# A change to a kernel

A Trainium2 kernel in raw Bass. Each change is traced through the code before it is run; then its result is given, and at the end why.

## The inputs

The reference program's inputs, by name, type and shape:

~~~text
L0_attn_x: float32 [4, 512, 256]
L0_attn_wq_codes: float32 [256, 2048]
L0_attn_wq_scales: float32 [8, 2048]
L0_attn_bq: float32 [2048]
L0_attn_wk_codes: float32 [256, 2048]
L0_attn_wk_scales: float32 [8, 2048]
L0_attn_bk: float32 [2048]
L0_attn_wv_codes: float32 [256, 2048]
L0_attn_wv_scales: float32 [8, 2048]
L0_attn_bv: float32 [2048]
L0_attn_wo_codes: float32 [2048, 256]
L0_attn_wo_scales: float32 [64, 256]
L0_attn_bo: float32 [256]
L0_ffn_router_w: float32 [64, 256]
L0_ffn_router_bias: float32 [64]
L0_ffn_gate_w: float32 [64, 64, 256]
L0_ffn_up_w: float32 [64, 64, 256]
L0_ffn_down_w: float32 [64, 256, 64]
L0_ffn_sh_gate_w: float32 [2, 256, 256]
L0_ffn_sh_up_w: float32 [2, 256, 256]
L0_ffn_sh_down_w: float32 [2, 256, 256]
~~~

## The kernel

This version passes the check below. Parts that the changes do not touch are left out, as marked.

~~~python
from contextlib import ExitStack
import numpy as np
import concourse.bass as bass
from concourse import mybir
F32 = mybir.dt.float32
F32R = mybir.dt.float32r
I32 = mybir.dt.int32
BF16 = mybir.dt.bfloat16
F16 = mybir.dt.float16
ACT = mybir.ActivationFunctionType
ALU = mybir.AluOpType
X = mybir.AxisListType.X
# ... lines 13 to 29 left out
H = 16
B = 4
# ... lines 32 to 34 left out
U = H * B
# ... lines 36 to 72 left out
def pair_of(u):
    return u // (2 * B)
def batch_of(u):
    return (u % (2 * B)) // 2
def head_of(u):
    return 2 * pair_of(u) + u % 2
# ... lines 79 to 82 left out
def macaron_layer(nc, a, out):
    rows = nc.dram_tensor("rows", (N, ROW), F32).ap()
    zrows = [nc.dram_tensor(f"zrows{n}", (K * N + NG * P, D), F32).ap() for n in range(2)]
    with ExitStack() as ctx:
# ... lines 87 to 229 left out
        def _(pe):
            def turn(C):
                pe.wait_ge(q["xn_ready"], C + 1)
                if C == 0:
                    pe.wait_ge(q["consts"], 2)
                elif C == 4:
                    pe.wait_ge(q["y_sb"], NG)
                elif 5 <= C < 8:
                    pe.wait_ge(q["q_lo"], 2 * (C - 4))
                    pe.wait_ge(q["k_lo"], 2 * (C - 4))
                elif C == 8:
                    pe.wait_ge(q["q_lo"], U)
                    pe.wait_ge(q["k_lo"], U)
                elif C > 8:
                    pe.wait_ge(q["sh_done"], C - 4)
                for h in range(2):
                    if 0 < C < 4:
                        pe.wait_ge(q["lo_done"], 2 * (C - 1) + h + 1)
                    for t in range(2):
                        for d in range(DC):
                            ins = pe.transpose(turn_bank(C)[h][:, d * 2 * P + t * P:d * 2 * P + (t + 1) * P],
                                               xn_of(C)[:, 2 * h + t, d * P:(d + 1) * P], ident[:])
                    ins.then_inc(q["xt_turned"], 1)
            def router(C):
                c = chunk_of(C)
                pe.wait_ge(q["lo_done"], 2 * C + 2)
                if C == 0:
                    pe.wait_ge(q["p_lo"], 1)
                if 2 <= C < 4:
                    pe.wait_ge(q["sh_done"], c - 1)
                for d in range(DC):
                    for k, u in enumerate(xT):
                        ins = pe.matmul(rl[c % 2][:], rw[:, d, :], u[:, d, (C % NCH) * CH:(C % NCH + 1) * CH],
                                        start=(d == 0 and k == 0), stop=(d == DC - 1 and k == 1))
                ins.then_inc(q["lgT_done"], 1)
            def logits(C):
                c = chunk_of(C)
                pe.wait_ge(q["lgT_sb"], c + 1)
                pe.wait_ge(q["pick_ready"], 1)
                for t in range(4):
                    ins = pe.matmul(rl[c % 2][:, t * E:(t + 1) * E], lgT[:, t * P:(t + 1) * P], pick[:], start=True, stop=True)
                ins.then_inc(q["lg_done"], 1)
            def gate_up(n):
# ... lines 273 to 275 left out
                elif n == 16:
                    pe.wait_ge(q["exp_done"], 4 * U)
                elif n == 17:
                    pe.wait_ge(q["v_sum"], U)
# ... lines 280 to 298 left out
            def down(c):
# ... lines 300 to 305 left out
                elif c == NCH:
                    pe.wait_ge(q["o_lo"], U)
                    pe.wait_ge(q["ax_added"], 2 * U)
# ... lines 309 to 381 left out
            def project(bank, n, u):
                b0, h = batch_of(u) * S, u % 2
                for d in range(DC):
                    ins = mm3(pe, bank[:], [t[:, 2 * n + d, h * HD:(h + 1) * HD] for t in w[pair_of(u) % 2]],
                              [t[:, d, b0:b0 + S] for t in xT], d == 0, d == DC - 1)
                return ins
            def queries(u):
                if u % (2 * B) == 0:
                    pe.wait_ge(q["aw_ready"], 4 * pair_of(u) + 1)
                if u < 2 * B:
                    pe.wait_ge(q["lo_done"], 2 * (4 + batch_of(u)) + 2)
                if u > 0:
                    pe.wait_ge(q["q_lo"], u)
                project(b_p0, 0, u).then_inc(q["q_done"], 1)
            def keys_of(u):
                if u % (2 * B) == 0:
                    pe.wait_ge(q["aw_ready"], 4 * pair_of(u) + 2)
                if u < 2 * B:
                    pe.wait_ge(q["lo_done"], 2 * (4 + batch_of(u)) + 2)
                if u > 0:
                    pe.wait_ge(q["k_lo"], u)
                project(b_p1, 1, u).then_inc(q["k_done"], 1)
            def norm(p):
                pe.wait_ge(q["squared"], p + 1)
                if p == 0:
                    pe.wait_ge(q["hid_ready"], 16)
                    pe.wait_ge(q["consts"], CONSTS + 1)
                else:
                    pe.wait_ge(q["v_sum"], 2 * B * p)
                pe.matmul(b_v[:, 0:2], ones[:], norms[:], start=True, stop=True).then_inc(q["normed"], 1)
            def values(n):
                if n < 2 * B:
                    pe.wait_ge(q["lo_done"], 2 * (4 + batch_of(n)) + 2)
                if n % (2 * B) == 0:
                    pe.wait_ge(q["aw_ready"], 4 * pair_of(n) + 3)
                    pe.wait_ge(q["scale_ready"], pair_of(n) + 1)
                if n > 0:
                    pe.wait_ge(q["v_sum"], n)
                for t in range(2):
                    t0 = batch_of(n) * S + (2 * (n % 2) + t) * P
                    for d in range(DC):
                        ins = mm3(pe, b_v[:, t * D:(t + 1) * D], [u[:, d, t0:t0 + P] for u in xT],
                                  [u[:, 4 + d, :] for u in w[pair_of(n) % 2]], d == 0, d == DC - 1)
                ins.then_inc(q["v_done"], 1)
            def scores(u, i):
                n = 4 * u + i
                if n < 3:
                    pe.wait_ge(q["hid_ready"], (15, 16, 16)[n])
                else:
                    pe.wait_ge(q["exp_done"], n - 2)
                if i == 0:
                    pe.wait_ge(q["q_lo"], u + 1)
                    pe.wait_ge(q["k_lo"], u + 1)
                mm3(pe, b_s[n % 3][:], [t[:, i * P:(i + 1) * P] for t in qT[u % 2]], [t[:] for t in kT[u % 2]],
                    True, True).then_inc(q["s_done"], 1)
            def probs_values(u, kb):
                if kb == 0:
                    for i in range(4):
                        pe.wait_ge(*turned_by(u, i))
                if kb % 2 == 0:
                    pe.wait_ge(q["v_lo"], 2 * (u // 2) + kb // 2 + 1)
                if kb == 0:
                    if u > 0:
                        pe.wait_ge(q["o_lo"], u)
                    else:
                        pe.wait_ge(q["x_added"], 2 * NCH)
                c = (u % 2) * HD
                ins = mm3(pe, b_o[:], [t[:, kb, c:c + HD] for t in v[(u // 2) % 2]], [pT[u % 2][:, 4 * k + kb, :] for k in range(2)],
                          kb == 0, kb == 3)
                ins.then_inc(q["pv_done"], 1)
            def output(u, o):
                if o == 0:
                    pe.wait_ge(q["o_lo"], u + 1)
                if 2 * u + o > 0:
                    pe.wait_ge(q["ax_added"], 2 * u + o)
                for t in range(2):
                    i = 2 * o + t
                    ins = mm3(pe, b_out[:, t * D:(t + 1) * D], [s[:, i * P:(i + 1) * P] for s in oT[u % 2]],
                              [s[:, 6 + u % 2, :] for s in w[pair_of(u) % 2]], True, True)
                ins.then_inc(q["out_done"], 1)
            turn(0)
            turn(1)
            router(0)
            logits(0)
            gate_up(0)
            turn(2)
            router(1)
            logits(1)
            router(2)
            turn(3)
            gate_up(1)
            logits(2)
            router(3)
            gate_up(2)
            logits(3)
# ... lines 477 to 484 left out
            table(0)
            gate_up(7)
            turn_expert(0)
            turn_expert(1)
            expert_in(0)
            expert_in(1)
            gate_up(8)
            turn_expert(2)
            expert_hidden(0)
            turn_expert(3)
            expert_out(0)
            expert_in(2)
            turn_expert(4)
            expert_hidden(1)
            expert_in(3)
            turn_expert(5)
            expert_hidden(2)
            expert_out(1)
            expert_hidden(3)
            expert_in(4)
            expert_in(5)
            expert_out(2)
            expert_hidden(4)
            expert_out(3)
            turn_expert(6)
            expert_in(6)
            turn_expert(7)
            turn_expert(8)
            expert_hidden(5)
            expert_in(7)
            turn_expert(9)
            expert_hidden(6)
            expert_out(4)
            gate_up(9)
            expert_hidden(7)
            expert_out(5)
            expert_in(8)
            expert_out(6)
            expert_in(9)
            turn_expert(10)
            expert_out(7)
            turn_expert(11)
            expert_in(10)
            turn_expert(12)
            expert_hidden(8)
            expert_hidden(9)
            expert_out(8)
            expert_hidden(10)
            expert_in(11)
            expert_in(12)
            expert_out(9)
            turn_expert(13)
            expert_hidden(11)
            expert_out(10)
            turn_expert(14)
            expert_hidden(12)
            expert_in(13)
            expert_out(11)
            turn_expert(15)
            expert_in(14)
            gate_up(10)
            expert_hidden(13)
            expert_out(12)
            expert_in(15)
            expert_out(13)
            expert_hidden(14)
            expert_out(14)
            expert_hidden(15)
            expert_out(15)
            down(1)
            for n in range(11, 14):
                gate_up(n)
            down(2)
            gate_up(14)
            turn(4)
            gate_up(15)
            queries(0)
            keys_of(0)
            down(3)
            norm(0)
# ... lines 565 to 601 stand in the diff
            output(62, 1)
            for kb in range(4):
                probs_values(63, kb)
            output(63, 0)
            output(63, 1)
            turn(10)
            router(10)
            logits(10)
            gate_up(18)
            turn(11)
            gate_up(19)
            router(11)
            logits(11)
            gate_up(20)
            turn_mask(1)
            gate_up(21)
            rank(1)
            gate_up(22)
            down(4)
            candidates(1)
            table(1)
            gate_up(23)
            turn_expert(16)
            turn_expert(17)
            expert_in(16)
            turn_expert(18)
            expert_in(17)
            gate_up(24)
            expert_hidden(16)
            turn_expert(19)
            expert_in(18)
            expert_out(16)
            expert_hidden(17)
            expert_out(17)
            expert_hidden(18)
            turn_expert(20)
            expert_in(19)
            expert_in(20)
            turn_expert(21)
            expert_out(18)
            turn_expert(22)
            expert_hidden(19)
            expert_in(21)
            turn_expert(23)
            expert_in(22)
            expert_hidden(20)
            turn_expert(24)
            expert_out(19)
            turn_expert(25)
            expert_in(23)
            turn_expert(26)
            expert_out(20)
            expert_in(24)
            expert_hidden(21)
            expert_hidden(22)
            expert_in(25)
            expert_out(21)
            expert_hidden(23)
            turn_expert(27)
            expert_out(22)
            expert_hidden(24)
            gate_up(25)
            expert_in(26)
            turn_expert(28)
            turn_expert(29)
            expert_hidden(25)
            expert_out(23)
            expert_hidden(26)
            expert_out(24)
            expert_in(27)
            expert_out(25)
            expert_in(28)
            turn_expert(30)
            expert_hidden(27)
            expert_out(26)
            expert_hidden(28)
            expert_in(29)
            expert_out(27)
            gate_up(26)
            expert_out(28)
# ... lines 682 to 698 left out
        def _(act):
# ... lines 700 to 708 left out
            def normalise(C):
# ... lines 710 to 714 left out
                elif C >= 10:
                    act.wait_ge(q["p_split"], 4 * U)
# ... lines 717 to 726 left out
            def silu(n):
                act.wait_ge(q["gu_done"], n + 1)
                if n in (16, 17):
                    act.wait_ge(*turned_by(U - 1, n - 16))
# ... lines 731 to 733 left out
            def hidden_high(n):
# ... lines 735 to 737 left out
                if n == 16:
                    act.wait_ge(q["pv_done"], 4 * (U - 1))
                act.activation(hT[0][:, n % SM, :], hid[n % 2][:], ACT.Copy).then_inc(q["hhi_done"], 1)
            def logits_out(C):
                c = chunk_of(C)
                act.wait_ge(q["lgT_done"], c + 1)
                if C == 8:
                    act.wait_ge(q["out_done"], 2 * 2 * B * (PAIRS - 1))
# ... lines 746 to 778 left out
            def queries(u):
                act.wait_ge(q["q_done"], u + 1)
                if u == 0:
                    act.wait_ge(q["bq_ready"], 1)
                if u >= 2:
                    act.wait_ge(q["s_done"], 4 * (u - 1))
                h = head_of(u)
                act.activation(qT[u % 2][0][:], b_p0[:], ACT.Identity, bias=bq[:, h:h + 1]).then_inc(q["q_hi"], 1)
            def keys_of(u):
                act.wait_ge(q["k_done"], u + 1)
                if u >= 2:
                    act.wait_ge(q["s_done"], 4 * (u - 1))
                h = head_of(u)
                act.activation(kT[u % 2][0][:], b_p1[:], ACT.Identity, bias=bk[:, h:h + 1]).then_inc(q["k_hi"], 1)
            def values(n):
                g, half = n // 2, n % 2
                act.wait_ge(q["v_sum"], n + 1)
                if g >= 2:
                    act.wait_ge(q["pv_done"], 8 * (g - 1))
                act.activation(v[g % 2][0][:, 2 * half:2 * half + 2, :].rearrange("p t f -> p (t f)"),
                               vs[half][:].rearrange("p t f -> p (t f)"), ACT.Copy).then_inc(q["v_hi"], 1)
            def exps(u, i):
                n = 4 * u + i
                if i == 0 and u >= 2:
                    act.wait_ge(q["rinv_ready"], u - 1)
                if n >= 4:
                    act.wait_ge(q["p_split"], n - 3)
                act.wait_ge(q["nmax_ready"], n + 1)
                act.activation(pr[n % 4][:], b_s[n % 3][:], ACT.Exp, bias=nmax[:, u % 2, i:i + 1], scale=-1.0,
                               accum_out=rsum[:, u % 2, i:i + 1]).then_inc(q["exp_done"], 1)
# ... lines 809 to 814 left out
            def outputs(u):
                p = pair_of(u) % 2
# ... lines 817 to 876 left out
            expert_hidden(1)
            expert_silu(2)
            expert_out(0)
            hidden_high(7)
            gathered(5)
            expert_silu(3)
            expert_hidden(2)
            expert_hidden(3)
            expert_out(1)
            expert_silu(4)
            expert_out(2)
            expert_silu(5)
            expert_hidden(4)
            gathered(6)
            silu(8)
            expert_silu(6)
            gathered(7)
            expert_hidden(5)
            gathered(8)
            expert_out(3)
            expert_out(4)
            expert_hidden(6)
            expert_silu(7)
            expert_hidden(7)
            silu(9)
            expert_silu(8)
            gathered(9)
            expert_out(5)
            expert_out(6)
            gathered(10)
            expert_silu(9)
            gathered(11)
            expert_hidden(8)
            expert_silu(10)
            expert_out(7)
            expert_hidden(9)
            expert_out(8)
            gathered(12)
            expert_silu(11)
            expert_hidden(10)
            expert_silu(12)
            gathered(13)
            expert_out(9)
            expert_hidden(11)
            gathered(14)
            expert_out(10)
            expert_hidden(12)
            expert_silu(13)
            expert_out(11)
            gathered(15)
            expert_hidden(13)
            expert_silu(14)
            expert_out(12)
            expert_out(13)
            expert_silu(15)
            expert_hidden(14)
            expert_out(14)
            expert_hidden(15)
            expert_out(15)
            silu(10)
            hidden_high(8)
            hidden_high(9)
            silu(11)
            hidden_high(10)
            hidden_high(11)
            silu(12)
            silu(13)
            hidden_high(12)
            normalise(4)
            silu(14)
            high(4)
            hidden_high(13)
            hidden_high(14)
            silu(15)
            hidden_high(15)
            squares(0)
            queries(0)
            keys_of(0)
            values(0)
            for u in range(U):
# ... lines 957 to 968 stand in the diff
                if u % (2 * B) == 6 and u < U - 2:
                    squares(pair_of(u) + 1)
                exps(u, 2)
# ... lines 972 to 982 stand in the diff
            normalise(9)
            high(9)
            logits_out(9)
            outputs(62)
            silu(16)
            silu(17)
            normalise(10)
            outputs(63)
            high(10)
            logits_out(10)
            hidden_high(16)
            normalise(11)
            hidden_high(17)
            silu(18)
            high(11)
            hidden_high(18)
            silu(19)
            logits_out(11)
            exp_weights(1)
            silu(20)
            mask_out(1)
            silu(21)
            for n in range(19, 22):
                hidden_high(n)
            silu(22)
            silu(23)
            gathered(16)
            gathered(17)
            expert_silu(16)
            gathered(18)
            expert_silu(17)
            expert_hidden(16)
            expert_out(16)
            expert_silu(18)
            expert_hidden(17)
            gathered(19)
            expert_out(17)
            gathered(20)
            expert_hidden(18)
            gathered(21)
            expert_silu(19)
            expert_silu(20)
            hidden_high(22)
            expert_out(18)
            expert_silu(21)
            gathered(22)
            expert_hidden(19)
            expert_silu(22)
            gathered(23)
            expert_hidden(20)
            gathered(24)
            expert_out(19)
            hidden_high(23)
            silu(24)
            gathered(25)
            expert_out(20)
            gathered(26)
            expert_hidden(21)
            expert_silu(23)
            expert_out(21)
            expert_hidden(22)
            expert_silu(24)
            expert_silu(25)
            expert_hidden(23)
            gathered(27)
            expert_out(22)
            expert_silu(26)
            expert_hidden(24)
            gathered(28)
            silu(25)
            expert_out(23)
            expert_hidden(25)
            expert_out(24)
            expert_silu(27)
            gathered(29)
            expert_hidden(26)
            expert_out(25)
            expert_silu(28)
            expert_hidden(27)
            expert_out(26)
# ... lines 1063 to 1091 left out
        def _(dve):
# ... lines 1093 to 1097 left out
            def statistics(C):
# ... lines 1099 to 1107 left out
                else:
                    dve.wait_ge(q["ax_added"], 2 * (U - 2 * B + 2 * (C - 8) + 2))
# ... lines 1110 to 1116 left out
                dve.tensor_scalar(veps[:, i:i + 4], mv[:, i:i + 4, 1], EPS, None, ALU.add).then_inc(q["veps_ready"], 1)
# ... lines 1118 to 1131 left out
            def picks():
                dve.wait_ge(q["consts"], 2)
                dve.tensor_tensor(pick[:], ident[:, 0:E], ident[:, E:2 * E], ALU.add).then_inc(q["pick_ready"], 1)
# ... lines 1135 to 1139 left out
            def route(C):
# ... lines 1141 to 1146 left out
                own.did(dve.tensor_tensor(lgb[s][:, :, 0:E], lg, rbias[:].unsqueeze(1).broadcast_to([P, 4, E]), ALU.add))
# ... lines 1148 to 1161 left out
            def hidden(n):
                dve.wait_ge(q["sil_done"], n + 1)
                if n in (16, 17):
                    dve.wait_ge(*turned_by(U - 1, n - 14))
# ... lines 1166 to 1168 left out
            def add_shared(c):
                if c == 2 * NCH - 1:
                    dve.wait_ge(q["x_done"], NT + 4)
                for o in range(2):
# ... lines 1173 to 1175 left out
                    dve.scalar_tensor_tensor(out=xs, in0=tb[o][:], scalar=0.5, in1=xs, op0=ALU.mult, op1=ALU.add
                                             ).then_inc(q["x_added"], 1)
            def sum_weights(lap):
                dve.wait_ge(q["masked"], lap + 1)
                own.did(dve.tensor_reduce(esum[:], ex[:], X, ALU.add))
# ... lines 1181 to 1213 left out
            def indices(lap):
                dve.wait_ge(q["tab_done"], lap + 1)
                own.did(dve.tensor_scalar(slot_f[:], rl1[:, 0:NG], -1.0, RANK + 4.0 * N + 3.0, ALU.mult, ALU.add))
# ... lines 1217 to 1221 left out
            def slot_weights(G):
# ... lines 1223 to 1228 left out
                dve.tensor_reduce(ws[:, g:g + 1], wtmp[s][:], X, ALU.add).then_inc(q["ws_ready"], 1)
# ... lines 1230 to 1236 left out
            def combine(I):
# ... lines 1238 to 1243 left out
                own.did(dve.tensor_tensor(zi[:, 0:2 * D], zi[:, 0:2 * D], zi[:, 2 * D:4 * D], ALU.add))
                own.wait()
                own.did(dve.tensor_tensor(zi[:, 0:D], zi[:, 0:D], zi[:, D:2 * D], ALU.add))
                own.wait()
                dve.wait_ge(q["x_added"], 2 * (NCH * lap + i // 4 + 1))
                dve.tensor_tensor(x[:, i, :], x[:, i, :], zi[:, 0:D], ALU.add).then_inc(q["x_done"], 1)
            def queries(u):
                h = head_of(u)
                dve.wait_ge(q["q_hi"], u + 1)
                dve.scalar_tensor_tensor(out=qT[u % 2][1][:], in0=b_p0[:], scalar=bq[:, h:h + 1],
                                         in1=f32(qT[u % 2][0][:]), op0=ALU.add, op1=ALU.subtract).then_inc(q["q_lo"], 1)
            def keys_of(u):
                h = head_of(u)
                dve.wait_ge(q["k_hi"], u + 1)
                dve.scalar_tensor_tensor(out=kT[u % 2][1][:], in0=b_p1[:], scalar=bk[:, h:h + 1],
                                         in1=f32(kT[u % 2][0][:]), op0=ALU.add, op1=ALU.subtract).then_inc(q["k_lo"], 1)
            def scales(p):
                s = p % 2
                dve.wait_ge(q["normed"], p + 1)
                own.did(dve.tensor_reduce(bound[:], b_v[:, 0:2], X, ALU.add))
                own.wait()
                own.did(dve.tensor_single_scalar(halves[:], bound[:].bitcast(I32), ZBITS + 1, ALU.arith_shift_right))
                own.wait()
                own.did(dve.tensor_scalar(v_scale[:, s:s + 1], halves[:], -float(2 ** ZBITS), 203.0 * 2 ** ZBITS, ALU.mult, ALU.add))
                own.did(dve.tensor_scalar(v_undo[:, s:s + 1], halves[:], float(2 ** ZBITS), 51.0 * 2 ** ZBITS, ALU.mult, ALU.add))
                own.wait()
                dve.tensor_scalar(bvb[s][:], bvb[s][:], v_scale[:, s:s + 1].bitcast(F32), None, ALU.mult
                                  ).then_inc(q["scale_ready"], 1)
            def values(n):
                s = pair_of(n) % 2
                dve.wait_ge(q["v_done"], n + 1)
                dve.wait_ge(q["scale_ready"], pair_of(n) + 1)
                if n >= 2:
                    dve.wait_ge(q["v_lo"], n - 1)
                dve.scalar_tensor_tensor(out=vs[n % 2][:], in0=b_v[:].rearrange("p (t f) -> p t f", t=2),
                                         scalar=v_scale[:, s:s + 1].bitcast(F32),
                                         in1=bvb[s][:].unsqueeze(1).broadcast_to([P, 2, 2 * HD]), op0=ALU.mult, op1=ALU.add
                                         ).then_inc(q["v_sum"], 1)
            def maxima(u, i):
                n = 4 * u + i
                dve.wait_ge(q["s_done"], n + 1)
                if n >= 2:
                    dve.wait_ge(q["nmax_ready"], n - 1)
                dve.tensor_scalar(junk[n % 2][:], b_s[n % 3][:], PBITS * float(np.log(2.0)), None, ALU.add, ALU.min,
                                  accum_out=nmax[:, u % 2, i:i + 1]).then_inc(q["nmax_ready"], 1)
            def sums(u):
                if u >= 4:
                    dve.wait_ge(q["ax_added"], 2 * (u - 3))
                dve.wait_ge(q["exp_done"], 4 * u + 4)
                dve.reciprocal(rinv[:, u % 4, :], rsum[:, u % 2, :]).then_inc(q["rinv_ready"], 1)
            def outputs(u):
                p = pair_of(u) % 2
# ... lines 1296 to 1298 left out
            def add(u, o):
                if pair_of(u) == BIASED + 1 and u % 2 == 0:
                    dve.wait_ge(q["bo_added"], batch_of(u) + 1)
                dve.wait_ge(q["out_done"], 2 * u + o + 1)
                for t in range(2):
                    i = 2 * o + t
                    xs = x[:, batch_of(u) * 4 + i, :]
                    ins = dve.scalar_tensor_tensor(out=xs, in0=b_out[:, t * D:(t + 1) * D],
                                                   scalar=rinv[:, u % 4, i:i + 1], in1=xs, op0=ALU.mult, op1=ALU.add)
                ins.then_inc(q["ax_added"], 1)
# ... lines 1309 to 1327 left out
            shift(2)
            picks()
            low_job(1)
            pads()
            low_job(2)
            low(1)
            route(0)
            shift(3)
            low(2)
            route(1)
            low_job(3)
            low(3)
            scale_bias()
            hidden(0)
            route(2)
            hidden(1)
            route(3)
            hidden(2)
            rank_keys(0)
            sum_weights(0)
            hidden(3)
            first_keys(0)
            hidden(4)
            for n in range(1, 4):
                first_keys(n)
            hidden(5)
            top_keys(0)
            indices(0)
            hidden(6)
            hidden(7)
            add_shared(0)
            expert_hidden(0)
            expert_hidden(1)
            slot_weights(0)
            slot_weights(1)
            expert_hidden(2)
            slot_weights(2)
            slot_weights(3)
            for n in range(3, 6):
                expert_hidden(n)
            hidden(8)
            slot_weights(4)
            slot_weights(5)
            expert_hidden(6)
            slot_weights(6)
            slot_weights(7)
            expert_hidden(7)
            slot_weights(8)
            hidden(9)
            expert_hidden(8)
            expert_hidden(9)
            slot_weights(9)
            expert_hidden(10)
            expert_hidden(11)
            slot_weights(10)
            expert_hidden(12)
            for n in range(11, 14):
                slot_weights(n)
            expert_hidden(13)
            expert_hidden(14)
            slot_weights(14)
            slot_weights(15)
            expert_hidden(15)
            add_shared(1)
            hidden(10)
            hidden(11)
            for n in range(0, 4):
                combine(n)
            statistics(4)
            hidden(12)
            shift(4)
            hidden(13)
            add_shared(2)
            low(4)
            hidden(14)
            hidden(15)
            combine(4)
            queries(0)
            scales(0)
            keys_of(0)
# ... lines 1408 to 1420 stand in the diff
                    statistics(5)
                    shift(5)
                maxima(u, 2)
# ... lines 1424 to 1449 stand in the diff
            route(9)
            outputs(62)
            add(62, 0)
            hidden(16)
            add(62, 1)
            hidden(17)
            statistics(10)
            shift(10)
            outputs(63)
            add(63, 0)
            add(63, 1)
            low(10)
            statistics(11)
            shift(11)
            route(10)
            low(11)
            hidden(18)
            route(11)
            hidden(19)
            hidden(20)
            sum_weights(1)
            rank_keys(1)
            for n in range(0, 4):
                first_keys(n)
            hidden(21)
            top_keys(1)
            indices(1)
            add_shared(4)
            hidden(22)
            hidden(23)
            expert_hidden(16)
            for n in range(16, 19):
                slot_weights(n)
            expert_hidden(17)
            for n in range(19, 22):
                slot_weights(n)
            expert_hidden(18)
            slot_weights(22)
            for n in range(19, 23):
                expert_hidden(n)
            for n in range(23, 26):
                slot_weights(n)
            hidden(24)
            expert_hidden(23)
            slot_weights(26)
            expert_hidden(24)
            expert_hidden(25)
            slot_weights(27)
            slot_weights(28)
            expert_hidden(26)
            slot_weights(29)
            hidden(25)
            expert_hidden(27)
            slot_weights(30)
            for n in range(28, 32):
                expert_hidden(n)
            slot_weights(31)
            hidden(26)
            hidden(27)
            add_shared(5)
            combine(16)
            hidden(28)
            combine(17)
            hidden(29)
            combine(18)
            combine(19)
            combine(20)
            add_shared(6)
            combine(21)
            hidden(30)
            combine(22)
            hidden(31)
            for n in range(23, 28):
                combine(n)
            add_shared(7)
        @block.gpsimd
        def _(pool):
            own = Chain(pool, q["consts"])
            def then(ins):
                own.did(ins)
# ... lines 1530 to 1536 left out
            def hidden_low(n):
# ... lines 1538 to 1542 left out
                elif n == 16:
                    pool.wait_ge(q["pv_done"], 4 * U)
# ... lines 1545 to 1576 left out
            def combine(I):
                zi = z[I % ZS]
                pool.wait_ge(z_in[I % ZS], 16 * (I // ZS + 1))
                pool.tensor_tensor(zi[:, 0:2 * D], zi[:, 0:2 * D], zi[:, 2 * D:4 * D], ALU.add).then_inc(q["zp_chain"], 1)
                pool.wait_ge(q["zp_chain"], 2 * (I - 8) + 1)
                pool.tensor_tensor(zi[:, 0:D], zi[:, 0:D], zi[:, D:2 * D], ALU.add).then_inc(q["zp_chain"], 1)
                pool.wait_ge(q["zp_chain"], 2 * (I - 8) + 2)
                pool.wait_ge(q["x_added"], 2 * (I // 4 + 1))
                pool.tensor_tensor(x[:, I, :], x[:, I, :], zi[:, 0:D], ALU.add).then_inc(q["xp_done"], 1)
            def scale_weights(p, j):
                codes, scales = raw_of(j)
                pool.wait_ge(q["aw_in"], 16 * (2 * p + j // 2 + 1))
                if j == 0:
                    pool.tensor_tensor(codes, codes, scales, ALU.mult).then_inc(q["q_mul"], 1)
                    pool.wait_ge(q["q_mul"], p + 1)
                    ins = pool.tensor_scalar(codes, codes, -SCALE, 1.0, ALU.mult, ALU.mult)
                else:
                    ins = pool.tensor_tensor(codes, codes, scales, ALU.mult)
                ins.then_inc(q["w_mul"], 1)
            def high_weights(p, j):
# ... lines 1597 to 1603 left out
                else:
                    pool.wait_ge(q["out_done"], 2 * 2 * B * (p - 1))
# ... lines 1606 to 1614 left out
            def add_bias(b):
                pool.wait_ge(q["in_bo"], 16)
                pool.wait_ge(q["ax_added"], 2 * (2 * B * BIASED + 2 * b + 2))
                pool.tensor_tensor(x[:, 4 * b:4 * b + 4, :], x[:, 4 * b:4 * b + 4, :], bo[:].unsqueeze(1).broadcast_to([P, 4, D]),
                                   ALU.add).then_inc(q["bo_added"], 1)
# ... lines 1620 to 1623 left out
            def values(n):
                g, half = n // 2, n % 2
                pool.wait_ge(q["v_hi"], n + 1)
                hi, lo = (t[:, 2 * half:2 * half + 2, :].rearrange("p t f -> p (t f)") for t in v[g % 2])
                pool.tensor_tensor(lo, vs[half][:].rearrange("p t f -> p (t f)"), hi, ALU.subtract).then_inc(q["v_lo"], 1)
# ... lines 1629 to 1713 left out
            values(0)
# ... lines 1715 to 1717 left out
            for u in range(U):
                for i in range(4):
# ... lines 1720 to 1722 left out
                    if i == 1:
# ... lines 1724 to 1727 left out
                        if u % (2 * B) >= 2 and pair_of(u) < PAIRS - 1 and u % (2 * B) < 6:
                            weights(pair_of(u) + 1, u % (2 * B) - 2)
                    if i == 3 and u == 5:
                        twice_identity()
                if u < U - 1:
                    values(u + 1)
                if pair_of(u) == BIASED and u % 2 == 0 and u % (2 * B) > 2:
                    add_bias(batch_of(u) - 2)
                if pair_of(u) == BIASED + 1 and u % 2 == 0 and u % (2 * B) < 4:
# ... lines 1737 to 1766 left out
        def _(sp):
            def load(G):
                if G == NG:
                    sp.wait_ge(q["out_done"], 2 * U)
# ... lines 1771 to 1823 left out
            def load_bias(p):
# ... lines 1825 to 1827 left out
                elif p > 1:
                    sp.wait_ge(q["v_sum"], 2 * B * (p - 1))
# ... lines 1830 to 1887 left out
            for u in range(U):
# ... lines 1889 to 1892 left out
                r, p = u % (2 * B), pair_of(u)
# ... lines 1894 to 1921 left out
def laid_out(t):
# ... lines 1923 to 1934 left out
    return {"x": t["x"].reshape(B, S // P, P, D).transpose(0, 2, 1, 3),
# ... lines 1936 to 1943 left out
def kernel(**inputs):
# ... lines 1945 to 1954 left out
    out = nc.dram_tensor("out", (B, S, D), F32, kind="ExternalOutput").ap()
# ... lines 1956 to 1958 left out
~~~

## The check

Each version is built for the chip and then run in the instruction-level simulator with its race detector on. The run must end, and the outputs must be finite and agree with the reference within bounds. A version can fail by a data race, a semaphore race, a deadlock, NaN or inf, wrong values, a read of memory that it has not written, or a refusal by the build. The simulator fills memory that was never written with NaN and refuses most reads of bytes that still belong to an earlier tile. The race detector takes semaphore waits and drains, with what follows from them, as order. Queue order serves between TensorE's matmuls and transposes, except in the row-tile case below; on another engine it does not order a compute instruction's write after an earlier compute instruction's read, whatever the distance. It also counts as data races, when nothing orders them, two engines on one PSUM bank and 32-partition quadrant, reads included; two matmuls from different row tiles of one tiling mode into one bank and quadrant; and two Pool instructions in which different Q7 cores both read or both write the same 16 partitions, the cores being counted from each operand's start partition. A wait on an engine's compute instruction covers its earlier compute instructions. Most reads of SBUF or PSUM bytes last written under another tensor's name are refused, padding included.

## Change 1, to the kernel above

~~~diff
--- before.py
+++ after.py
@@ -565,37 +565,35 @@
             values(0)
             for u in range(U):
                 scores(u, 0)
+                scores(u, 1)
                 if u in (1, 3, 5):
                     turn(5 + u // 2)
                 if u < U - 1:
-                    queries(u + 1)
-                scores(u, 1)
-                if u >= 2:
-                    output(u - 2, 0)
+                    keys_of(u + 1)
                 scores(u, 2)
-                if u < U - 1:
-                    if u % (2 * B) == 2 * B - 1:
-                        norm(pair_of(u) + 1)
-                    keys_of(u + 1)
-                if u >= 2:
-                    output(u - 2, 1)
+                if u >= 1:
+                    probs_values(u - 1, 0)
                 scores(u, 3)
                 if u == U - 1:
                     turn(8)
                     router(8)
                     logits(8)
                 if u >= 1:
-                    probs_values(u - 1, 0)
-                    probs_values(u - 1, 1)
+                    for kb in range(1, 4):
+                        probs_values(u - 1, kb)
+                if u >= 2:
+                    output(u - 2, 0)
                 if u < U - 1:
+                    if u % (2 * B) == 2 * B - 1:
+                        norm(pair_of(u) + 1)
+                    queries(u + 1)
                     values(u + 1)
                 else:
                     turn(9)
                     router(9)
                     logits(9)
-                if u >= 1:
-                    probs_values(u - 1, 2)
-                    probs_values(u - 1, 3)
+                if u >= 2:
+                    output(u - 2, 1)
             gate_up(16)
             output(62, 0)
             gate_up(17)
@@ -957,12 +955,10 @@
                 if u >= 2:
                     outputs(u - 2)
                 exps(u, 0)
+                exps(u, 1)
                 if u in (1, 3, 5):
                     high(5 + u // 2)
-                if u < U - 1:
-                    queries(u + 1)
                 probs_high(u, 0)
-                exps(u, 1)
                 probs_high(u, 1)
                 if u in (0, 2, 4):
                     normalise(5 + u // 2)
@@ -972,11 +968,11 @@
                 probs_high(u, 2)
                 if u == 62:
                     normalise(8)
-                if u < U - 1:
-                    keys_of(u + 1)
                 exps(u, 3)
                 probs_high(u, 3)
                 if u < U - 1:
+                    keys_of(u + 1)
+                    queries(u + 1)
                     values(u + 1)
             high(8)
             logits_out(8)
@@ -1408,13 +1404,11 @@
             values(0)
             for u in range(U):
                 maxima(u, 0)
+                maxima(u, 1)
                 if u >= 2:
                     outputs(u - 2)
                 if u in (1, 3, 5):
                     low(5 + u // 2)
-                maxima(u, 1)
-                if u < U - 1:
-                    queries(u + 1)
                 if u == 0:
                     for n in range(5, 8):
                         combine(n)
@@ -1424,26 +1418,26 @@
                 if u in (2, 4):
                     statistics(5 + u // 2)
                     shift(5 + u // 2)
-                if u >= 2:
-                    add(u - 2, 0)
-                if u < U - 1:
-                    if u % (2 * B) == 2 * B - 1:
-                        scales(pair_of(u) + 1)
-                    keys_of(u + 1)
-                if u >= 2:
-                    add(u - 2, 1)
                 maxima(u, 3)
                 if u == 0:
                     add_shared(3)
+                sums(u)
+                if u >= 2:
+                    add(u - 2, 0)
                 if u in (60, 62):
                     statistics(u // 2 - 22)
                 if u in (61, 63):
                     shift(u // 2 - 22)
                 if u == 61:
                     pads()
-                sums(u)
                 if u < U - 1:
+                    keys_of(u + 1)
+                    if u % (2 * B) == 2 * B - 1:
+                        scales(pair_of(u) + 1)
+                    queries(u + 1)
                     values(u + 1)
+                if u >= 2:
+                    add(u - 2, 1)
             low(8)
             route(8)
             low(9)
~~~

### Trace

1. Hunks, in order.
 - PE loop: `scores(u, 1)` moves ahead of `turn`. `keys_of(u + 1)` (b_p1) moves before `scores(u, 2)`, and `probs_values(u - 1, 0)` (b_o) before `scores(u, 3)`. `output(u - 2, 0)` (b_out) moves from before `scores(u, 2)` to after the probs_values. norm, `queries(u + 1)` (b_p0) and values (b_v) follow it, and `output(u - 2, 1)` ends the trip.
 - ACT: `exps(u, 1)` moves ahead of high and `probs_high(u, 0)`. keys_of, then queries, come after `probs_high(u, 3)`.
 - DVE first part: `maxima(u, 1)` moves before outputs and low, and queries leaves.
 - DVE second part: `sums(u)` moves up, before `add(u - 2, 0)`. keys_of, scales, queries and values follow, and `add(u - 2, 1)` comes last.
 - Semaphores involved: s_done, exp_done, q_lo, k_lo, v_sum, o_lo, out_done, ax_added, rinv_ready, lo_done.

2. Does issuing scores earlier overwrite a live b_s bank? `pe.wait_ge(q["exp_done"], n - 2)` covers exps n-3, the last reader of bank n%3. For u=1, i=1, n=5 it needs exp_done 3, which is (0,2). exps(n-3) had itself waited for nmax_ready, so maxima is finished too. Closed by that wait.

3. Are two exps before the first probs_high safe? exps(u,1), n=4u+1, waits `p_split` 4u-2, which belongs to trip u-1. Slots pr[n%4] of the two differ, so no overwrite and no cycle arise.

4. Early keys_of: at u=1, `turn(5)` waits q_lo 2 and k_lo 2, so both projections of u=0 and u=1 are consumed. keys_of(2) then waits lo_done 2*(4+1)+2 = 12, met by low(5). DVE runs low(5) after maxima(1,1), and ACT runs high(5) after exps(1,1); both need only scores(1,0) and scores(1,1), already issued. No cycle. ACT keys_of(2) waits s_done 4, so kT[0] is free.

5. rinv: `sums(u)` waits ax_added 2*(u-3), i.e. add(u-4,1), which ends trip u-2. add(u-2,0) reads rinv of sums(u-2). ACT exps(u,0) waits rinv_ready u-1, and sums(u) waits exp_done 4u+4 just before that add, so the same-engine read after write is ordered.

6. Pair edge, u=7: PE norm(1) waits v_sum 8, given by values(7) in trip 6. DVE runs keys_of(8), then scales(1), which waits normed 2. PE values(8) waits scale_ready 2. PE queries(8) lies between and needs only q_lo 8 and aw_ready 5. This chain has no cycle in the printed lines.

7. Middle trip, u=20. output(18,0) waits ax_added 36, from add(17,1), last of DVE trip 19. Its out_done 36 comes from output(17,1), last of PE trip 19. output(18,1) waits ax_added 37, from add(18,0), which DVE runs before keys_of(21). The order agrees on both engines.

8. Last trip, u=63: does the moved output still precede what waits on it? PE now issues scores(63,2), probs_values(62,0), scores(63,3), then `turn(8)`, `router(8)`, `logits(8)`, and only afterwards probs_values(62,1..3), output(61,0), turn(9), router(9), logits(9), output(61,1).
 - router(8) has `pe.wait_ge(q["lo_done"], 2 * C + 2)`, so it needs 18.
 - The counts tie two increments to each chunk: turn(C) waits `2 * (C - 1) + h + 1`, and queries waits `2 * (4 + batch_of(u)) + 2`. Chunks 0 to 7 therefore give 16. The body of low is left out, but `low(8)` is the call that supplies 17 and 18, and it stands after the DVE loop.

9. Before low(8), DVE trip 63 must pass `add(61, 0)`, whose `dve.wait_ge(q["out_done"], 2 * u + o + 1)` needs 123. Increment 123 comes from PE output(61,0), queued behind router(8). PE waits for lo_done 18 and DVE waits for out_done 123. The PSUM page of the Trainium skill calls the VectorE queue strict FIFO, and the TensorE page says MATMULs stay in program order, with only LDWEIGHTS pulled ahead, so neither can step over its wait.

10. Could another engine break the ring? out_done comes only from PE output; ACT's high(8), also after its loop, does not supply it. In the old order both output(61,·) preceded scores(63,3), hence router(8), so DVE could reach low(8). The new order removed that. A second ring of the same kind exists: router(9) waits for low(9), while add(61,1), ahead of low(9), waits for output(61,1), behind router(9).

11. Weighing: the bank, rinv and projection moves close on their waits. The ring at u=63 is met on every schedule, after all earlier trips run cleanly. Forecast: the kernel stops with PE at router(8) and DVE at add(61,0), a deadlock.

Verdict before the run: it deadlocks (chance of passing: 3 in 100).

### Result

The version deadlocked.

~~~text
DeadlockException: Deadlock detected!
simulate(): machine quiescent with 15 timeline(s) still parked — deadlock:
  Core 0: PE waits for DVE, DVE waits for PE.
  Core 0: PE is stuck at I-6275 (Matmult, kernel.py:262): lo_done (Sem109) is 16 and must be >= 18. DVE I-13093 (TensorTensor, kernel.py:1126) would add 1, but comes 6 instructions after I-13084, where DVE is stuck; 7 more instructions would add to it.
  Core 0: DVE is stuck at I-13084 (TensorScalarPtr, kernel.py:1302): out_done (Sem176) is 122 and must be >= 123. PE I-6302 (Matmult, kernel.py:82) would add 1, but comes 24 instructions after I-6275, where PE is stuck; 5 more instructions would add to it.
  Core 0: PL is stuck at I-14747 (EventSemaphore, just before kernel.py:1530): veps_ready (Sem103) is 10 and must be >= 11. DVE I-13163 (TensorScalarPtr, kernel.py:1113) would add 1, but comes 53 instructions after I-13084,
~~~

## Trying a fix

Steps 8 to 10 found this ring: PE in `router(8)` has lo_done 16 of 18, DVE in `add(61, 0)` has out_done 122 of 123. Both `output(61, ...)` calls must precede `turn(8)`, which also breaks the second ring at `router(9)`. The message is cut after PL.

~~~diff
--- before.py
+++ after.py
@@ -576,4 +576,6 @@
                 scores(u, 3)
                 if u == U - 1:
+                    output(u - 2, 0)
+                    output(u - 2, 1)
                     turn(8)
                     router(8)
@@ -582,5 +584,5 @@
                     for kb in range(1, 4):
                         probs_values(u - 1, kb)
-                if u >= 2:
+                if 2 <= u < U - 1:
                     output(u - 2, 0)
                 if u < U - 1:
@@ -593,5 +595,5 @@
                     router(9)
                     logits(9)
-                if u >= 2:
+                if 2 <= u < U - 1:
                     output(u - 2, 1)
             gate_up(16)
~~~

After `scores(63, 3)`, DVE can finish `sums(63)`. Then `output(61, 0)`, `add(61, 0)`, `output(61, 1)` and `add(61, 1)` alternate, and `low(8)` is reachable before `router(8)` needs it. Each output is still issued once, in order. The remaining risk is a hidden wait or shared memory in the tail that the deadlock masked; the outputs preceded `turn(8)` in the passing version too, so that risk looks small. Chance of passing: 90 in 100.

The patched version passed the check.

The run confirms that the patch cures the fault: trip 63 completes and the race detector is silent; it was not run on a chip. "must precede `turn(8)`" is too strong: with DVE's order kept, to break the cycle both outputs have to come before `router(8)`, so by the counts the gap after `turn(8)` would break it too; that place was not run, and the banks of `turn_bank(8)` are not printed. Given up, in the last trip only, is the new place of the outputs behind `probs_values(62, 1)` to `probs_values(62, 3)`. The hunks were not tested singly.

## Why change 1 failed

The rule comes from the code's semaphore counts together with the skill pages: VectorE's queue is strict FIFO and matmuls keep program order, so a call queued behind a wait cannot supply what that wait depends on. A chip would therefore hang too (not run).

In the kernel before the change both outputs of unit 61 preceded `scores(63, 3)`, and so `router(8)`.

The trace in hindsight. Steps 8 and 9 decided it. Step 8 rested on the left-out body of `low`, inferring two increments per chunk and that `low(8)` supplies 17 and 18; the message bears this out, with 16 present and the stuck DVE ahead of the next increment. Step 10's second ring, `router(9)` against `add(61, 1)`, follows from the printed order but was not reached in the run. `add(61, 1)` also stands ahead of `low(8)`, so `output(61, 1)` has to precede `router(8)` already; the patched version sees to that. Step 4 is too narrow where it says that both need only `scores(1, 0)` and `scores(1, 1)`: `exps(1, 1)` also waits for `p_split` 2, which step 3 places in the trip before, so the step's conclusion stands. Bank reuse in step 2, the early projections in step 4 and the pair edge in step 6 raised nothing in the failing run before the stop, and the patched version keeps those moves.

To carry over. When calls are reordered in a pipelined loop shared by several in-order engines, walk separately each trip that holds special calls, here the last: for each such call, check that the increments it waits for do not sit, on another engine, behind a wait that depends, directly or through further engines, on work now queued after the call.
